# Self-attention phase: rebalancing work between ScalarE and VectorE, and reordering the TensorE, ScalarE and VectorE streams

A Trainium2 kernel in raw Bass, reviewed for correctness before it was run.

## The reference

~~~python
import numpy as np
import jax
import jax.numpy as jnp
def _softmax(x, axis=-1):
    return jax.nn.softmax(x, axis=axis)
def _gelu(x):
    return jax.nn.gelu(x, approximate=True)
def _silu(x):
    return jax.nn.silu(x)
def _sigmoid(x):
    return jax.nn.sigmoid(x)
def _layernorm(x, axis=-1, eps=1e-05):
    m = jnp.mean(x, axis=axis, keepdims=True)
    v = jnp.var(x, axis=axis, keepdims=True)
    return (x - m) / jnp.sqrt(v + eps)
def _scatter_add(tgt, idx, src, axis=0):
    return tgt.at[idx].add(src)
def _segment_sum(src, seg, n):
    return jax.ops.segment_sum(src, seg, n)
kernel_name = 'mk_decoder_preln_d1_seqx_r4_b41b0b'
def setup_inputs(seed: int=0):
    np.random.seed(seed)
    _w = jnp.asarray
    def _rec_inputs():
        import jax
        import jax.numpy as jnp
        _rk = jax.random.key(seed)
        x = 7.22e-05 + 1 * jax.random.normal(jax.random.fold_in(_rk, 1), (2, 512, 512), jnp.float32)
        _lenS = 512 - jax.random.randint(jax.random.fold_in(_rk, 7), (2,), 0, max(1, 512 // 4) + 1, jnp.int32)
        _lenS2 = 1024 - jax.random.randint(jax.random.fold_in(_rk, 8), (2,), 0, max(1, 1024 // 4) + 1, jnp.int32)
        _ctx_2048P = jax.random.normal(jax.random.fold_in(_rk, 11), (2, 16, 512), jnp.float32)
        _ctx_2048c = jax.random.dirichlet(jax.random.fold_in(_rk, 511), 0.3 * jnp.ones((16,), jnp.float32), (2, 1024))
        _ctx_2048t = jnp.einsum('bsk,bkd->bsd', _ctx_2048c, _ctx_2048P)
        _ctx_2048t = _ctx_2048t * jax.lax.rsqrt(jnp.mean(jnp.square(_ctx_2048t)) + 1e-12) * 0.953939
        ctx_2048 = -0.000514642 + 1.00011 * (_ctx_2048t + 0.3 * jax.random.normal(jax.random.fold_in(_rk, 611), (2, 1024, 512), jnp.float32))
        return (x, ctx_2048)
    x, ctx_2048 = _rec_inputs()
    def _L0_attn_setup():
        import jax, jax.numpy as jnp
        import numpy as np
        B, T, HID = (1, 512, 512)
        H = 16
        D = HID // H
        EPS = 1e-05
        def _layer_norm(x, eps=1e-05):
            mu = jnp.mean(x, axis=-1, keepdims=True)
            var = jnp.mean((x - mu) ** 2, axis=-1, keepdims=True)
            return (x - mu) * jax.lax.rsqrt(var + eps)
        def _feature_map(x, gamma, beta):
            return _layer_norm(x * gamma + beta)
        key = jax.random.key(seed)
        ks = jax.random.split(key, 8)
        s = HID ** (-0.5)
        return {'hidden_states': jax.random.normal(ks[0], (B, T, HID), jnp.float32), 'Wq': jax.random.normal(ks[1], (HID, HID), jnp.float32) * s, 'Wk': jax.random.normal(ks[2], (HID, HID), jnp.float32) * s, 'Wv': jax.random.normal(ks[3], (HID, HID), jnp.float32) * s, 'Wo': jax.random.normal(ks[4], (HID, HID), jnp.float32) * s, 'gamma': 1.0 + 0.1 * jax.random.normal(ks[5], (D,), jnp.float32), 'beta': 0.1 * jax.random.normal(ks[6], (D,), jnp.float32)}
    _L0_attn_all = _L0_attn_setup()
    _L0_attn_in = {k: v for k, v in _L0_attn_all.items() if k in ('Wq', 'Wk', 'Wv', 'Wo', 'gamma', 'beta')}
    del _L0_attn_all
    def _L0_xattn_setup():
        import jax, jax.numpy as jnp
        import numpy as np
        D_MODEL = 512
        NUM_HEADS = 16
        HEAD_DIM = D_MODEL // NUM_HEADS
        def _fq_sym(x, axis):
            s = jnp.max(jnp.abs(x), axis=axis, keepdims=True) / 127.0
            s = jnp.maximum(s, 1e-08)
            q = jnp.clip(jnp.round(x / s), -127.0, 127.0) * s
            return x + jax.lax.stop_gradient(q - x)
        def _fq_unsigned(x, axis):
            s = jnp.max(x, axis=axis, keepdims=True) / 255.0
            s = jnp.maximum(s, 1e-08)
            q = jnp.clip(jnp.round(x / s), 0.0, 255.0) * s
            return x + jax.lax.stop_gradient(q - x)
        key = jax.random.key(seed)
        ks = jax.random.split(key, 8)
        B, N, M, C = (2, 512, 128, D_MODEL)
        return {'x': jax.random.normal(ks[0], (B, N, C), jnp.float32), 'cond': jax.random.normal(ks[1], (B, M, C), jnp.float32), 'Wq': jax.random.normal(ks[2], (C, C), jnp.float32) * 0.02, 'bq': jnp.zeros((C,), jnp.float32), 'Wkv': jax.random.normal(ks[3], (C, 2 * C), jnp.float32) * 0.02, 'bkv': jnp.zeros((2 * C,), jnp.float32), 'Wp': jax.random.normal(ks[4], (C, C), jnp.float32) * 0.02, 'bp': jnp.zeros((C,), jnp.float32)}
    _L0_xattn_all = _L0_xattn_setup()
    _L0_xattn_in = {k: v for k, v in _L0_xattn_all.items() if k in ('Wq', 'bq', 'Wkv', 'bkv', 'Wp', 'bp')}
    del _L0_xattn_all
    def _L0_ffn_setup():
        import jax, jax.numpy as jnp
        import numpy as np
        E = 8
        K = 2
        C = 512
        I = 352
        IS = I * 2
        B, T = (2, 512)
        key = jax.random.key(seed)
        ks = jax.random.split(key, 9)
        s = 0.02
        return {'x': jax.random.normal(ks[0], (B, T, C), dtype=jnp.float32), 'gate_w': jax.random.normal(ks[1], (E, C), dtype=jnp.float32) * s, 'w1': jax.random.normal(ks[2], (E, I, C), dtype=jnp.float32) * s, 'w2': jax.random.normal(ks[3], (E, I, C), dtype=jnp.float32) * s, 'w3': jax.random.normal(ks[4], (E, C, I), dtype=jnp.float32) * s, 'sw1': jax.random.normal(ks[5], (IS, C), dtype=jnp.float32) * s, 'sw2': jax.random.normal(ks[6], (IS, C), dtype=jnp.float32) * s, 'sw3': jax.random.normal(ks[7], (C, IS), dtype=jnp.float32) * s}
    _L0_ffn_all = _L0_ffn_setup()
    _L0_ffn_in = {k: v for k, v in _L0_ffn_all.items() if k in ('gate_w', 'w1', 'w2', 'w3', 'sw1', 'sw2', 'sw3')}
    del _L0_ffn_all
    return {'x': x, 'ctx_2048': ctx_2048, 'L0_attn_Wq': _L0_attn_in['Wq'], 'L0_attn_Wk': _L0_attn_in['Wk'], 'L0_attn_Wv': _L0_attn_in['Wv'], 'L0_attn_Wo': _L0_attn_in['Wo'], 'L0_attn_gamma': _L0_attn_in['gamma'], 'L0_attn_beta': _L0_attn_in['beta'], 'L0_xattn_Wq': _L0_xattn_in['Wq'], 'L0_xattn_bq': _L0_xattn_in['bq'], 'L0_xattn_Wkv': _L0_xattn_in['Wkv'], 'L0_xattn_bkv': _L0_xattn_in['bkv'], 'L0_xattn_Wp': _L0_xattn_in['Wp'], 'L0_xattn_bp': _L0_xattn_in['bp'], 'L0_ffn_gate_w': _L0_ffn_in['gate_w'], 'L0_ffn_w1': _L0_ffn_in['w1'], 'L0_ffn_w2': _L0_ffn_in['w2'], 'L0_ffn_w3': _L0_ffn_in['w3'], 'L0_ffn_sw1': _L0_ffn_in['sw1'], 'L0_ffn_sw2': _L0_ffn_in['sw2'], 'L0_ffn_sw3': _L0_ffn_in['sw3']}
def reference(x, ctx_2048, L0_attn_Wq, L0_attn_Wk, L0_attn_Wv, L0_attn_Wo, L0_attn_gamma, L0_attn_beta, L0_xattn_Wq, L0_xattn_bq, L0_xattn_Wkv, L0_xattn_bkv, L0_xattn_Wp, L0_xattn_bp, L0_ffn_gate_w, L0_ffn_w1, L0_ffn_w2, L0_ffn_w3, L0_ffn_sw1, L0_ffn_sw2, L0_ffn_sw3):
    import jax
    import jax.numpy as jnp
    def _L0_attn_ref(hidden_states, Wq, Wk, Wv, Wo, gamma, beta):
        import jax, jax.numpy as jnp
        import numpy as np
        B, T, HID = (1, 512, 512)
        H = 16
        D = HID // H
        EPS = 1e-05
        def _layer_norm(x, eps=1e-05):
            mu = jnp.mean(x, axis=-1, keepdims=True)
            var = jnp.mean((x - mu) ** 2, axis=-1, keepdims=True)
            return (x - mu) * jax.lax.rsqrt(var + eps)
        def _feature_map(x, gamma, beta):
            return _layer_norm(x * gamma + beta)
        b, t, _ = hidden_states.shape
        q = (hidden_states @ Wq.T).reshape(b, t, H, D)
        k = (hidden_states @ Wk.T).reshape(b, t, H, D)
        v = (hidden_states @ Wv.T).reshape(b, t, H, D)
        q = _feature_map(q, gamma, beta)
        k = _feature_map(k, gamma, beta)
        q = q * D ** (-0.5)
        attn = jnp.einsum('bqhd,bkhd->bhqk', q, k) ** 2
        mask = jnp.tril(jnp.ones((t, t), dtype=bool))
        attn = jnp.where(mask, attn, 0.0)
        o = jnp.einsum('bhqk,bkhd->bqhd', attn, v)
        z = jnp.sum(attn, axis=-1)
        o = o / (jnp.swapaxes(z, 1, 2)[..., None] + EPS)
        o = o.reshape(b, t, H * D)
        return o @ Wo.T
    def _L0_xattn_ref(x, cond, Wq, bq, Wkv, bkv, Wp, bp):
        import jax, jax.numpy as jnp
        import numpy as np
        D_MODEL = 512
        NUM_HEADS = 16
        HEAD_DIM = D_MODEL // NUM_HEADS
        def _fq_sym(x, axis):
            s = jnp.max(jnp.abs(x), axis=axis, keepdims=True) / 127.0
            s = jnp.maximum(s, 1e-08)
            q = jnp.clip(jnp.round(x / s), -127.0, 127.0) * s
            return x + jax.lax.stop_gradient(q - x)
        def _fq_unsigned(x, axis):
            s = jnp.max(x, axis=axis, keepdims=True) / 255.0
            s = jnp.maximum(s, 1e-08)
            q = jnp.clip(jnp.round(x / s), 0.0, 255.0) * s
            return x + jax.lax.stop_gradient(q - x)
        B, N, C = x.shape
        H, hd = (NUM_HEADS, HEAD_DIM)
        q = (x @ Wq + bq).reshape(1, B * N, H, hd)
        kv = (cond @ Wkv + bkv).reshape(1, -1, 2, H, hd)
        k, v = (kv[:, :, 0], kv[:, :, 1])
        scale = 1.0 / np.sqrt(hd).astype(np.float32)
        q = jnp.transpose(q * scale, (0, 2, 1, 3))
        k = jnp.transpose(k, (0, 2, 1, 3))
        v = jnp.transpose(v, (0, 2, 1, 3))
        q = _fq_sym(q, axis=-1)
        k = _fq_sym(k, axis=-1)
        v = _fq_sym(v, axis=2)
        attn = jnp.einsum('bhqd,bhkd->bhqk', q, k)
        attn = jax.nn.softmax(attn.astype(jnp.float32), axis=-1)
        attn = _fq_unsigned(attn, axis=-1)
        out = jnp.einsum('bhqk,bhkd->bhqd', attn, v)
        out = jnp.transpose(out, (0, 2, 1, 3)).reshape(B, N, C)
        return out @ Wp + bp
    def _L0_ffn_ref(x, gate_w, w1, w2, w3, sw1, sw2, sw3):
        import jax, jax.numpy as jnp
        import numpy as np
        E = 8
        K = 2
        C = 512
        I = 352
        IS = I * 2
        B, T = (2, 512)
        Bq, Tq, Cq = x.shape
        xf = x.reshape(-1, Cq)
        logits = xf @ gate_w.T
        probs = jax.nn.softmax(logits.astype(jnp.float32), axis=-1)
        topk_p, topk_i = jax.lax.top_k(probs, K)
        comb = (jax.nn.one_hot(topk_i, E, dtype=jnp.float32) * topk_p[..., None]).sum(axis=1).astype(x.dtype)
        h1 = jnp.einsum('nc,eic->eni', xf, w1)
        h2 = jnp.einsum('nc,eic->eni', xf, w2)
        h = jax.nn.silu(h1) * h2
        eo = jnp.einsum('eni,eci->enc', h, w3)
        y = jnp.einsum('enc,ne->nc', eo, comb).reshape(Bq, Tq, Cq)
        sh = jax.nn.silu(xf @ sw1.T) * (xf @ sw2.T) @ sw3.T
        return y + sh.reshape(Bq, Tq, Cq)
    x = x + _L0_attn_ref(_layernorm(x, axis=-1), L0_attn_Wq, L0_attn_Wk, L0_attn_Wv, L0_attn_Wo, L0_attn_gamma, L0_attn_beta)
    x = x + _L0_xattn_ref(_layernorm(x, axis=-1), ctx_2048, L0_xattn_Wq, L0_xattn_bq, L0_xattn_Wkv, L0_xattn_bkv, L0_xattn_Wp, L0_xattn_bp)
    x = x + _L0_ffn_ref(_layernorm(x, axis=-1), L0_ffn_gate_w, L0_ffn_w1, L0_ffn_w2, L0_ffn_w3, L0_ffn_sw1, L0_ffn_sw2, L0_ffn_sw3)
    return x
_drawn_inputs = setup_inputs
def setup_inputs(seed=0):
    import zlib
    import numpy as np
    out = dict(_drawn_inputs(seed))
    spreads = {'L0_xattn_bq': (0.0, 0.8), 'L0_xattn_bkv': (0.0, 0.1), 'L0_xattn_bp': (0.0, 0.1)}
    factors = {'L0_xattn_Wq': 7.973,
     'L0_ffn_gate_w': 5.63,
     'L0_ffn_w1': 4.838,
     'L0_ffn_w2': 4.734,
     'L0_ffn_w3': 4.749,
     'L0_ffn_sw1': 4.129,
     'L0_ffn_sw2': 4.053,
     'L0_ffn_sw3': 4.039}
    for name, (base, spread) in spreads.items():
        noise = np.random.default_rng([zlib.crc32(name.encode()), seed]).standard_normal(out[name].shape)
        drawn = base * np.exp(spread * noise) if base else spread * noise
        out[name] = jnp.asarray(drawn.astype(out[name].dtype))
    for name, factor in factors.items():
        out[name] = (out[name] * factor).astype(out[name].dtype)
    return out
~~~

## The kernel before

This version passed the check below.

Parts that the change does not touch are left out, as marked.

~~~python
from contextlib import ExitStack
from math import log
import concourse.bass as bass
from concourse import mybir
F32 = mybir.dt.float32
F32R = mybir.dt.float32r
BF16 = mybir.dt.bfloat16
F16 = mybir.dt.float16
I16 = mybir.dt.int16
U32 = mybir.dt.uint32
I32 = mybir.dt.int32
ALU = mybir.AluOpType
ACT = mybir.ActivationFunctionType
AX_X = mybir.AxisListType.X
ABSMAX = bass.bass_isa.ReduceOp.absmax
P = 128
B, S, C = 2, 512, 512
TOKENS = B * S
TT = TOKENS // P
H, D = 16, 32
CK = C // P
HG = C // P
GH = P // D
BT = S // P
KEYS = 2 * 1024
KT = KEYS // P
LN_EPS = 1e-05
ATT_EPS = 1e-05
MAGIC = 12582912.0
QMAX = 127.0
PMAX = 255.0
LN_PMAX = log(PMAX)
Q_FLOOR = 1e-08
def row_halves(ap, n):
    return ap.rearrange("p (n w) -> p n w", n=n)
def constants(nc, ctx):
    def sb(name, shape, dt):
        return ctx.enter_context(nc.sbuf_tensor(name, shape, dt))
# ... lines 39 to 44 left out
    made = ctx.enter_context(nc.semaphore("const_made"))
# ... lines 46 to 61 left out
Z_TURNS = [("z", 0), ("z", 1), ("z", 2), ("q", 0), ("k", 0), ("z", 3), ("q", 1), ("k", 1), ("z", 4), ("q", 2), ("k", 2),
           ("z", 5), ("q", 3), ("k", 3), ("q", 4), ("k", 4), ("z", 6), ("z", 7), ("q", 5), ("k", 5), ("q", 6), ("k", 6),
           ("q", 7), ("k", 7)]
RING = 6
PARTS = 3
def turn_of(what, n):
    return Z_TURNS.index((what, n))
def self_attention(nc, x_dram, w_dram, gamma_dram, beta_dram, wkv_dram, wkv_in, stage, x_res, ident, mask, minus_half,
                   slots_dram):
    with ExitStack() as ctx:
        def sb(name, shape, dt):
            return ctx.enter_context(nc.sbuf_tensor(name, shape, dt))
        def psum(name, shape, dt):
            return ctx.enter_context(nc.psum_tensor(name, shape, dt))
        made = []
        def sem(name):
            made.append(ctx.enter_context(nc.semaphore("sa_" + name)))
# ... lines 79 to 95 left out
        vsum = sb("sa_vsum", [P, 2, 2 * H], F32)
        root = sb("sa_root", [P, 2, 2 * H], F32)
        rsq = sb("sa_rsq", [P, 2, 2 * H], F32)
        qT = sb("sa_qT", [P, HG, S], F32)
        kT = sb("sa_kT", [P, HG, S], F32)
        v = sb("sa_v", [P, TT, C], F32)
        ones = sb("sa_ones", [P, D], F32)
        zero = sb("sa_zero", [P, C], F32)
        eps = sb("sa_eps", [P, 2], F32)
        rec = sb("sa_rec", [P, S], F32)
        num_sb = sb("sa_num", [P, S], F32)
        o32 = sb("sa_o32", [P, S], F32)
        oT_hi = sb("sa_oT_hi", [P, HG, S], F32R)
        oT_lo = sb("sa_oT_lo", [P, HG, S], F32R)
        tb = [psum(f"sa_tb{i}", [P, 512], F32) for i in range(2)]
        pj = [psum(f"sa_pj{i}", [P, 512], F32) for i in range(2)]
# ... lines 112 to 144 left out
        nd_read = sem("nd_read")
        o32_ok = sem("o32_ok")
        ohi_ok = sem("ohi_ok")
        olo_ok = sem("olo_ok")
        out_ok = sem("out_ok")
# ... lines 150 to 152 left out
        STEPS = HG * PARTS
# ... lines 154 to 159 left out
        ROUNDS = [slice(0, 1), slice(1, 2), slice(2, 4), slice(4, 6), slice(6, TT)]
# ... lines 161 to 167 left out
        def _(sp):
# ... lines 169 to 183 left out
            sp.dma_start(slots_dram.rearrange("(u p) c -> p u c", p=P),
                         zero[:, :].unsqueeze(1).broadcast_to([P, RUNS, C])).then_inc(slots_zero, 16)
            sp.wait_ge(av_ok, B * HG * BT)
            wkv = wkv_dram.rearrange("(k p) n -> p k n", p=P)
            for m in range(2):
# ... lines 189 to 191 left out
        def _(pool):
            pool.memset(ones[:, :], 1.0).then_inc(made_ok, 1)
            pool.memset(eps[:, 0:1], ATT_EPS * D).then_inc(made_ok, 1)
            pool.memset(eps[:, 1:2], ATT_EPS).then_inc(made_ok, 1)
            pool.memset(zero[:, :], 0.0).then_inc(made_ok, 1)
            def power(r):
# ... lines 198 to 209 left out
            def low_out(n):
                pool.wait_ge(ohi_ok, n + 1)
                pool.tensor_tensor(oT_lo[:, n % HG, :], o32[:, :], oT_hi[:, n % HG, :].bitcast(F32),
                                   ALU.subtract).then_inc(olo_ok, 1)
            for r in range(4):
# ... lines 215 to 217 left out
            power(4)
            for n in range(B * HG):
                if n == HG:
                    low_out(n - 1)
                for kt in range(BT):
                    mask_tile(n, kt)
                if n % HG:
                    low_out(n - 1)
            low_out(B * HG - 1)
        @block.scalar
        def _(act):
            nc.scalar.dma_start(gam[:, :], gamma_dram.partition_broadcast(P)).then_inc(gb_in, 16)
            nc.scalar.dma_start(bet[:, :], beta_dram.partition_broadcast(P)).then_inc(gb_in, 16)
            def high_weights(m, i):
                if m < 2:
                    act.wait_ge(gamma_ok, 2 * m + i + 1)
                else:
                    act.wait_ge(w_in[m + 1], 16)
                nc.scalar.copy(w_hi[:, m, 2 * i:2 * i + 2, :], halves(m)[i]).then_inc(w_hi_ok, 1)
            def high_wo():
                act.wait_ge(w_in[4], 16)
                nc.scalar.copy(w_hi[:, 3, :, :], w_raw[:, 3, :, :]).then_inc(w_hi_ok, 1)
            def read_z(n):
                act.wait_ge(zT_ok, n + 1)
                nc.scalar.copy(row_halves(z_hi[:, n % 2, :, :].rearrange("p k n -> p (k n)"), CK),
                               row_halves(tb[turn_of("z", n) % 2][:, :], CK)).then_inc(zhi_ok, 1)
            def read_v(n):
                act.wait_ge(qkv_ok, 3 * n + 3)
                nc.scalar.copy(v[:, n, :], pj[(3 * n + 2) % 2][:, :]).then_inc(v_read, 1)
            def read_qkT(n):
                for i, (what, dst) in enumerate((("q", qT), ("k", kT))):
                    act.wait_ge(qkT_ok, 2 * n + i + 1)
                    nc.scalar.copy(dst[:, :, n % BT * P:(n % BT + 1) * P],
                                   row_halves(tb[turn_of(what, n) % 2][:, :], HG)).then_inc(qkT_read, 1)
            def square_features(n):
                act.wait_ge(c_ok, n + 1)
                nc.scalar.activation(sq[:, n % 2, :, :], y[:, n % 2, :, :], ACT.Square).then_inc(sq_ok, 1)
            def roots(n):
                act.wait_ge(vs_ok, n + 1)
                nc.scalar.activation(root[:, n % 2, 0:H], vsum[:, n % 2, 0:H], ACT.Sqrt, bias=eps[:, 0:1])
                nc.scalar.activation(root[:, n % 2, H:2 * H], vsum[:, n % 2, H:2 * H], ACT.Sqrt, bias=eps[:, 1:2],
                                     scale=1.0 / D).then_inc(root_ok, 1)
            def squares(n):
                for part in range(PARTS):
                    if n:
                        act.wait_ge(av_ok, (n - 1) * BT + (BT if part == PARTS - 1 else part + 1))
                    cols = slice(part * P, S) if part < PARTS - 1 else slice(0, 3 * P)
                    for j in range(GH):
                        use = (n * PARTS + part) * GH + j
                        act.wait_ge(s_ok, use + 1)
                        nc.scalar.activation(att[:, part, j, cols], ring[use % RING][:, cols], ACT.Square).then_inc(att_ok, 1)
            def high_out(n):
                act.wait_ge(o32_ok, n + 1)
                nc.scalar.copy(oT_hi[:, n % HG, :], o32[:, :]).then_inc(ohi_ok, 1)
            act.wait_ge(made_ok, 3)
            read_z(0)
            high_weights(0, 0)
            high_weights(0, 1)
            high_weights(1, 0)
            high_weights(1, 1)
            high_weights(2, 0)
            high_weights(2, 1)
            read_z(1)
            for n in range(4):
                if n >= 1:
                    read_z(n + 1)
                read_v(n)
                if n >= 1:
                    read_qkT(n - 1)
                square_features(n)
                roots(n)
                if n == 0:
                    high_wo()
            read_z(5)
            read_v(4)
            read_qkT(3)
            squares(0)
            square_features(4)
            squares(1)
            high_out(0)
            roots(4)
            squares(2)
            high_out(1)
            squares(3)
            high_out(2)
            read_qkT(4)
            read_z(6)
            high_out(3)
            read_v(5)
            square_features(5)
            roots(5)
            read_z(7)
            read_v(6)
            read_qkT(5)
            square_features(6)
            roots(6)
            read_v(7)
            read_qkT(6)
            square_features(7)
            roots(7)
            read_qkT(7)
            for n in range(HG, 2 * HG):
                squares(n)
                if n > HG:
                    high_out(n - 1)
            high_out(2 * HG - 1)
        @block.vector
        def _(v_):
            links = [0]
            def link(ins):
                links[0] += 1
                ins.then_inc(dve, 1)
                v_.wait_ge(dve, links[0])
            def statistics(r):
                tiles = ROUNDS[r]
                v_.wait_ge(x_in[r], 16)
                for t in range(tiles.start, tiles.stop):
                    link(nc.vector.bn_stats(stats[:, t % 2, :], x_res[:, t, :]))
                    link(nc.vector.bn_aggr(mv[:, t, :], stats[:, t % 2, :]))
                nc.vector.tensor_scalar(ve[:, tiles], mv[:, tiles, 1], LN_EPS, None, ALU.add).then_inc(ve_ok, 1)
            def norm(n):
                v_.wait_ge(rstd_ok, round_of(n) + 1)
                if n >= 2:
                    v_.wait_ge(zT_ok, n - 1)
                nc.vector.tensor_scalar(z[:, n % 2, :], x_res[:, n, :], mv[:, n, 0:1], rstd[:, n:n + 1],
                                        ALU.subtract, ALU.mult).then_inc(z_ok, 1)
            def low_z(n):
                v_.wait_ge(zhi_ok, n + 1)
                nc.vector.tensor_tensor(z_lo[:, n % 2, :, :], row_halves(tb[turn_of("z", n) % 2][:, :], CK),
                                        z_hi[:, n % 2, :, :].bitcast(F32), ALU.subtract).then_inc(zlo_ok, 1)
            def by_gamma(m, i):
                v_.wait_ge(w_in[i if m == 0 else 2], 16)
                nc.vector.tensor_tensor(halves(m)[i], halves(m)[i], gam[:, :].unsqueeze(1).broadcast_to([P, 2, C]),
                                        ALU.mult).then_inc(gamma_ok, 1)
            def low_weights(m, i):
                v_.wait_ge(w_hi_ok, 2 * m + i + 1)
                nc.vector.tensor_tensor(w_lo[:, m, 2 * i:2 * i + 2, :], halves(m)[i],
                                        w_hi[:, m, 2 * i:2 * i + 2, :].bitcast(F32), ALU.subtract).then_inc(w_lo_ok, 1)
            def add_beta(n):
                if n >= 2:
                    v_.wait_ge(qkT_ok, 2 * (n - 1))
                for i in range(2):
                    v_.wait_ge(qkv_ok, 3 * n + i + 1)
                    nc.vector.tensor_tensor(y[:, n % 2, i * H:(i + 1) * H, :].rearrange("p h d -> p (h d)"),
                                            pj[(3 * n + i) % 2][:, :], bet[:, :], ALU.add).then_inc(qk_read, 1)
            def centre(n):
                v_.wait_ge(qk_read, 2 * n + 2)
                link(nc.vector.tensor_reduce(msum[:, n % 2, :], y[:, n % 2, :, :], AX_X, ALU.add))
                nc.vector.scalar_tensor_tensor(out=y[:, n % 2, :, :],
                                               in0=msum[:, n % 2, :].unsqueeze(2).broadcast_to([P, 2 * H, D]),
                                               scalar=-1.0 / D, in1=y[:, n % 2, :, :],
                                               op0=ALU.mult, op1=ALU.add).then_inc(c_ok, 1)
            def variances(n):
                v_.wait_ge(sq_ok, n + 1)
                nc.vector.tensor_reduce(vsum[:, n % 2, :], sq[:, n % 2, :, :], AX_X, ALU.add).then_inc(vs_ok, 1)
            def finish_features(n):
                v_.wait_ge(root_ok, n + 1)
                link(nc.vector.reciprocal(rsq[:, n % 2, :], root[:, n % 2, :]))
                nc.vector.tensor_tensor(y[:, n % 2, :, :], y[:, n % 2, :, :],
                                        rsq[:, n % 2, :].unsqueeze(2).broadcast_to([P, 2 * H, D]),
                                        ALU.mult).then_inc(n_ok, 1)
            def take_sums(n):
                v_.wait_ge(av_ok, BT * (n + 1))
                if n:
                    v_.wait_ge(o32_ok, n)
                nc.vector.tensor_scalar(rec[:, :], den[:, :], ATT_EPS, None, ALU.add).then_inc(nd_read, 1)
                nc.vector.tensor_copy(num_sb[:, :], num[:, :]).then_inc(nd_read, 1)
            def divide(n):
                v_.wait_ge(nd_read, 2 * n + 2)
                link(nc.vector.reciprocal(rec[:, :], rec[:, :]))
                if n:
                    v_.wait_ge(olo_ok, n)
                nc.vector.tensor_tensor(o32[:, :], num_sb[:, :], rec[:, :], ALU.mult).then_inc(o32_ok, 1)
            def add_out(n):
                v_.wait_ge(out_ok, n + 1)
                nc.vector.tensor_tensor(x_res[:, n, :], x_res[:, n, :], out_bank(n)[:, :], ALU.add).then_inc(out_read, 1)
            statistics(0)
            norm(0)
            v_.wait_ge(gb_in, 32)
            by_gamma(0, 0)
            by_gamma(0, 1)
            low_z(0)
            low_weights(0, 0)
            low_weights(0, 1)
            statistics(1)
            by_gamma(1, 0)
            by_gamma(1, 1)
            norm(1)
            low_weights(1, 0)
            low_weights(1, 1)
            low_weights(2, 0)
            low_weights(2, 1)
            low_z(1)
            add_beta(0)
            statistics(2)
            centre(0)
            norm(2)
            variances(0)
            for n in range(1, 5):
                low_z(n + 1)
                if n + 2 < 7:
                    norm(n + 2)
                add_beta(n)
                finish_features(n - 1)
                centre(n)
                if n == 1:
                    statistics(3)
                if n == 3:
                    statistics(4)
                if n < 4:
                    variances(n)
            take_sums(0)
            variances(4)
            divide(0)
            take_sums(1)
            divide(1)
            finish_features(4)
            take_sums(2)
            divide(2)
            take_sums(3)
            low_z(6)
            norm(7)
            divide(HG - 1)
            add_beta(5)
            centre(5)
            variances(5)
            low_z(7)
            add_beta(6)
            finish_features(5)
            centre(6)
            variances(6)
            add_beta(7)
            finish_features(6)
            centre(7)
            variances(7)
            finish_features(7)
            for n in range(BT):
                add_out(n)
            for n in range(HG, 2 * HG):
                take_sums(n)
                divide(n)
            for n in range(BT, TT):
                add_out(n)
        @block.tensor
        def _(pe):
            def project(out, hi, lo, m, count, chunks=range(CK), first=False):
                for k in chunks:
                    if first and k % 2 == 0:
                        pe.wait_ge(w_lo_ok, 2 * m + k // 2 + 1)
                    for i, (a, w) in enumerate(((hi, w_hi), (lo, w_hi), (hi, w_lo))):
                        ins = nc.tensor.matmul(out, a(k), w[:, m, k, :], start=(k == 0 and i == 0),
                                               stop=(k == CK - 1 and i == 2))
                if k == CK - 1:
                    ins.then_inc(count, 1)
            def bank_free(what, n):
                turn = turn_of(what, n)
                if turn >= 2:
                    what, n = Z_TURNS[turn - 2]
                    if what == "z":
                        pe.wait_ge(zlo_ok, n + 1)
                    else:
                        pe.wait_ge(qkT_read, 2 * n + (what == "k") + 1)
            def transpose_z(n):
                pe.wait_ge(z_ok, n + 1)
# ... lines 482 to 486 left out
            def transpose_qk(n):
                pe.wait_ge(n_ok, n + 1)
                for i, what in enumerate("qk"):
                    bank_free(what, n)
                    for g in range(HG):
                        ins = nc.tensor.transpose(
                            tb[turn_of(what, n) % 2][:, g * P:(g + 1) * P],
                            y[:, n % 2, i * H + g * GH:i * H + (g + 1) * GH, :].rearrange("p h d -> p (h d)"),
                            ident[:, :])
                    ins.then_inc(qkT_ok, 1)
            def project_qkv(n, ms=range(3)):
                pe.wait_ge(zlo_ok, n + 1)
                for m in ms:
# ... lines 500 to 506 left out
            def scores(step):
                n, part = step // PARTS, step % PARTS
                hg = n % HG
                if step * GH + GH > RING:
                    pe.wait_ge(att_ok, step * GH + GH - RING)
# ... lines 512 to 517 left out
                        if kt != 2:
                            ins.then_inc(s_ok, 1)
            def values(step):
                n, part = step // PARTS, step % PARTS
                b, hg = n // HG, n % HG
                if part == 0 and hg:
                    pe.wait_ge(nd_read, 2 * n)
                for kt in ((0,), (1,), (2, 3))[part]:
                    pe.wait_ge(masked, n * BT + kt + 1)
                    for j in range(GH):
                        rows = slice(D * j, D * (j + 1))
                        nc.tensor.matmul(num[rows, kt * P:S], v[:, b * BT + kt, (hg * GH + j) * D:(hg * GH + j + 1) * D],
                                         spread(kt, j), start=(kt == 0), stop=(kt == BT - 1))
                    for j in range(GH):
                        rows = slice(D * j, D * (j + 1))
                        ins = nc.tensor.matmul(den[rows, kt * P:S], ones[:, :], spread(kt, j),
                                               start=(kt == 0), stop=(kt == BT - 1))
                    ins.then_inc(av_ok, 1)
            def attention(b, tiles):
                first, end = b * STEPS, (b + 1) * STEPS
                pe.wait_ge(qkT_read, 2 * BT * (b + 1))
                pe.wait_ge(zlo_ok, min(TT, BT * (b + 1) + 2))
                if b:
                    pe.wait_ge(out_read, BT - 1)
                scores(first)
                scores(first + 1)
                pe.wait_ge(v_read, tiles)
                pe.wait_ge(qk_read, 2 * tiles)
                if b:
                    output(BT - 1, range(HG))
                    pe.wait_ge(out_read, BT)
                for step in range(first, end):
                    if step + 2 < end:
                        scores(step + 2)
                    values(step)
            def output(n, groups):
                t = n % BT
                project(out_bank(n)[:, :], lambda k: oT_hi[:, k, t * P:(t + 1) * P], lambda k: oT_lo[:, k, t * P:(t + 1) * P],
                        3, out_ok, groups)
            pe.wait_ge(made_ok, 3)
            transpose_z(0)
            project_qkv(0, [0])
            transpose_z(1)
            project_qkv(0, [1, 2])
            for n in range(1, 5):
                transpose_z(n + 1)
                project_qkv(n)
                transpose_qk(n - 1)
            attention(0, BT + 1)
            transpose_qk(4)
            pe.wait_ge(att_ok, STEPS * GH)
            transpose_z(6)
            pe.wait_ge(nd_read, 2 * HG)
            project_qkv(5)
            transpose_z(7)
            project_qkv(6)
            transpose_qk(5)
            project_qkv(7)
            transpose_qk(6)
            pe.wait_ge(olo_ok, HG)
            pe.wait_ge(wo_lo_ok, CK)
            for n in range(BT - 1):
                output(n, range(HG))
            transpose_qk(7)
            attention(1, TT)
            pe.wait_ge(att_ok, 2 * STEPS * GH)
            pe.wait_ge(olo_ok, 2 * HG - 1)
            for n in range(BT, TT):
                output(n, range(HG - 1))
            pe.wait_ge(olo_ok, 2 * HG)
            for n in range(BT, TT):
                output(n, [HG - 1])
            pe.wait_ge(out_read, TT)
    return [s.num for s in made]
LOOP_TILES = 4
BLOCK_TILES = 2
BLOCKS = LOOP_TILES // BLOCK_TILES
def there(n, count):
    return not isinstance(n, int) or 0 <= n < count
def at_least(n, first):
    return not isinstance(n, int) or n >= first
def wkv_place(stage):
    return stage[:, KT - 2 * CK:KT, :].rearrange("p (k m) c -> p k (m c)", k=CK)
def normalise_statistics(v_, nc, x_res, stats, mv, ve, chain, ve_ok):
    for t in range(TT):
        nc.vector.bn_stats(stats[:, t, :], x_res[:, t, :]).then_inc(chain, 1)
    v_.wait_ge(chain, TT)
    for t in range(TT):
        nc.vector.bn_aggr(mv[:, t, :], stats[:, t, :]).then_inc(chain, 1)
    v_.wait_ge(chain, 2 * TT)
    nc.vector.tensor_scalar(ve[:, :], mv[:, :, 1], LN_EPS, None, ALU.add).then_inc(ve_ok, 1)
def context_keys_values(nc, ctxT_dram, wkv_in, wq_dram, wq_raw, wq_in, bkv_dram, k_parts, v_raw, v_top,
                        x_res, mv, rstd, minus_half, ident_bf):
    with ExitStack() as ctx:
        def sb(name, shape, dt):
            return ctx.enter_context(nc.sbuf_tensor(name, shape, dt))
        def psum(name, shape, dt):
            return ctx.enter_context(nc.psum_tensor(name, shape, dt))
        def sem(name):
            return ctx.enter_context(nc.semaphore("ck_" + name))
# ... lines 618 to 667 left out
        TURNS = KT // LOOP_TILES
        LAG = 4
# ... lines 670 to 724 left out
        def _(act):
            for m in range(2):
                act.wait_ge(w_in[m], 16)
                nc.scalar.copy(w_hi[:, :, m * C:(m + 1) * C], w_raw[:, :, m * C:(m + 1) * C]).then_inc(whi_ok, 1)
                if m == 0:
                    act.wait_ge(raw_in[0], 16)
                    nc.scalar.copy(c_hi[:, 0, :, :], raw_tile(0)).then_inc(chi_ok, 1)
            def step_of(t, n, turn):
                u = t % 2
                if there(n, KT) and not (isinstance(n, int) and n == 0):
                    if t % BLOCK_TILES == 0:
                        act.wait_ge(raw_in[t // BLOCK_TILES], 16 * turn + 16)
                    if at_least(n, 2):
                        act.wait_ge(v_ok, n - 1)
                    nc.scalar.copy(c_hi[:, u, :, :], raw_tile(t)).then_inc(chi_ok, 1)
                if there(n - 4, KT):
                    act.wait_ge(tr_ok, n - 3)
                    nc.scalar.copy(k_parts[0:3 * D, :, bass.ds((n - 4) * P, P)], tr[u][:, :, :]).then_inc(tr_read, 1)
                if there(n - 2, KT):
                    act.wait_ge(kq_ok, n - 1)
                    nc.scalar.copy(parts[:, u, :, 0, :], kq[:, :, :]).then_inc(hi_ok, 1)
                    act.wait_ge(rest_ok, n - 1)
                    nc.scalar.copy(parts[:, u, :, 1, :], rest[:, u, :, :]).then_inc(mid_ok, 1)
            tiles(act, step_of)
        @block.vector
        def _(v_):
            def per_head(x):
                return x.unsqueeze(2).broadcast_to([P, H, D])
            LINKS = 4
# ... lines 754 to 830 left out
HALF = KEYS // 2
HKT = KT // 2
def cross_queries(nc, w_raw, w_in, bq_dram, x_res, mv, rstd, q_int, q_step, q_nstep, v_raw, v_int, v_step,
                  ident, ident_bf):
    scale = float(D) ** -0.5
    with ExitStack() as ctx:
        def sb(name, shape, dt):
            return ctx.enter_context(nc.sbuf_tensor(name, shape, dt))
        def psum(name, shape, dt):
            return ctx.enter_context(nc.psum_tensor(name, shape, dt))
        def sem(name):
            return ctx.enter_context(nc.semaphore("cq_" + name))
# ... lines 843 to 874 left out
        LAG = 3
        halves = (slice(0, CK // 2), slice(CK // 2, CK))
        V_TILES = KT // TT
# ... lines 878 to 898 left out
        def _(act):
            act.wait_ge(w_in, 16)
            for m in range(2):
                nc.scalar.copy(w_hi[:, halves[m], :], w_raw[:, halves[m], :]).then_inc(whi_ok, 1)
            def step_of(t, n):
                if there(n, TT):
                    act.wait_ge(zT_ok, n + 1)
                    if at_least(n, 2):
                        act.wait_ge(pq_ok, n - 1)
                    nc.scalar.copy(z_hi[:, t, :, :], row_halves(tz[t][:, :], CK)).then_inc(zhi_ok, 1)
                if there(n - 2, TT):
                    act.wait_ge(q1_ok, n - 1)
                    nc.scalar.copy(q3[:, t, :, :, :],
                                   q1[:, t, :, :].unsqueeze(2).broadcast_to([P, H, 3, D])).then_inc(q3_ok, 1)
                if there(n - 3, TT):
                    act.wait_ge(tq_ok, n - 2)
                    nc.scalar.copy(q_int[0:3 * D, bass.ds(n - 3, 1), :, :].rearrange("p a h n -> p (a h) n"),
                                   tq[1 - t][:, :, :]).then_inc(tq_read, 1)
            tiles(act, step_of)
        @block.vector
        def _(v_):
            def per_head(x):
                return x[:, :].unsqueeze(2).broadcast_to([P, H, D])
            LINKS = 4
# ... lines 923 to 1005 left out
def cross_scores(nc, k_parts, v_int, q_int, q_step, q_nstep, o_raw, z_sum, wp_dram, bp_dram, wp, ident16):
    with ExitStack() as ctx:
        def sb(name, shape, dt):
            return ctx.enter_context(nc.sbuf_tensor(name, shape, dt))
        def psum(name, shape, dt):
            return ctx.enter_context(nc.psum_tensor(name, shape, dt))
        def sem(name):
            return ctx.enter_context(nc.semaphore("cs_" + name))
# ... lines 1014 to 1044 left out
        UNITS = TT * H
# ... lines 1046 to 1070 left out
        def _(act):
            def keep_sums(t, n):
                act.wait_ge(ea_ok, n)
                nc.scalar.copy(z_sum[:, t, :, :], z_now[:, :, :]).then_inc(act_tile, 1)
                act.wait_ge(act_tile, 2 * t + 2)
            def step(t, h, n):
# ... lines 1077 to 1079 left out
                if h == 0:
                    if at_least(n, H):
                        keep_sums(t - 1, n)
                    nc.scalar.copy(step_now[:, :], q_step[:, t, :]).then_inc(act_tile, 1)
                    act.wait_ge(act_tile, 2 * t + 1)
                for half, s, made, used in ((1, s_b, eb_ok, tb_ok), (0, s_a[u], ea_ok, ta_ok)):
# ... lines 1086 to 1093 left out
                if at_least(n, 2):
                    act.wait_ge(av_ok, n - 1)
                nc.scalar.copy(pT[:, u, HKT:KT, :], tp[:, :, :].bitcast(I16)).then_inc(rb_ok, 1)
            units(act, step)
            keep_sums(TT - 1, UNITS)
# ... lines 1099 to 1180 left out
def cross_output(nc, x_res, mv, rstd, o_raw, z_sum, v_step, w_hi, w_lo, bias, ident, minus_half, used):
    with ExitStack() as ctx:
        def sb(name, shape, dt):
            return ctx.enter_context(nc.sbuf_tensor(name, shape, dt))
        def psum(name, shape, dt):
            return ctx.enter_context(nc.psum_tensor(name, shape, dt))
        def sem(name):
            return ctx.enter_context(nc.semaphore("co_" + name))
# ... lines 1189 to 1198 left out
        oT_ok = sem("oT_ok")
        ohi_ok = sem("ohi_ok")
        olo_ok = sem("olo_ok")
        xb_ok = sem("xb_ok")
# ... lines 1203 to 1213 left out
        def _(act):
            def step_of(n, t):
                if n < TT:
                    act.wait_ge(oT_ok, n + 1)
                    if n >= 2:
                        act.wait_ge(y_ok, n - 1)
                    nc.scalar.copy(o_hi[:, t, :, :], row_halves(to[t][:, :], CK)).then_inc(ohi_ok, 1)
            tiles(step_of)
        @block.gpsimd
# ... lines 1223 to 1236 left out
        def _(v_):
# ... lines 1238 to 1248 left out
            def step_of(n, t):
                if n + 1 < TT:
                    scale(n + 1)
                if n < TT:
                    v_.wait_ge(ohi_ok, n + 1)
                    nc.vector.tensor_tensor(o_lo[:, t, :, :], row_halves(to[t][:, :], CK), o_hi[:, t, :, :].bitcast(F32),
                                            ALU.subtract).then_inc(olo_ok, 1)
# ... lines 1256 to 1288 left out
def cross_attention(nc, wq, bq, ctxT, wkv_in, bkv, wp, bp, v_raw, x_res, mv, rstd, ident, minus_half, ident16, ident_bf, used):
    with ExitStack() as ctx:
        def sb(name, shape, dt):
            return ctx.enter_context(nc.sbuf_tensor(name, shape, dt))
# ... lines 1293 to 1297 left out
        wq_in = ctx.enter_context(nc.semaphore("wq_in"))
# ... lines 1299 to 1313 left out
E_N, I_W = 8, 352
SHARED_W = 2 * I_W
SHARED = -(-SHARED_W // P)
GROUP = 2
FIRST = 2 * GROUP
RAW = 3
HALF_T = TOKENS // 2
TOP = 2
RUNS = TOKENS * TOP // P + E_N - 1
UP_W = CK * 2 * I_W
DN = -(-I_W // P)
EXPERT_W = UP_W + DN * C
LATE = 1
LAST_RUN = [min(TOKENS // P * (e + 1), RUNS - E_N + e + 1) - 1 for e in range(E_N)]
def run_rows(dram, u):
    return dram[u * P:(u + 1) * P, :]
def feed_forward(nc, gate_dram, rank_dram, starts_dram, w_dram, experts_dram, slots_dram, y_dram, out_dram, x_res, mv,
                 rstd, ident, mask):
    with ExitStack() as ctx:
        def sb(name, shape, dt):
            return ctx.enter_context(nc.sbuf_tensor(name, shape, dt))
        def psum(name, shape, dt):
            return ctx.enter_context(nc.psum_tensor(name, shape, dt))
        def sem(name):
            return ctx.enter_context(nc.semaphore("ff_" + name))
        with ExitStack() as first_room:
            def first(name, shape, dt):
                return first_room.enter_context(nc.sbuf_tensor(name, shape, dt))
# ... lines 1342 to 1372 left out
        with ExitStack() as last_room:
            def last(name, shape, dt):
                return last_room.enter_context(nc.sbuf_tensor(name, shape, dt))
# ... lines 1376 to 1473 left out
        HALVES = 2 * FIRST
        SUMS = TT * (FIRST // GROUP)
# ... lines 1476 to 1517 left out
        def _(act):
            def split_up(c):
                act.wait_ge(w_in[c % RAW], 16 * (c // RAW + 1))
                if 2 <= c < FIRST:
                    act.wait_ge(h2_ok, 2 * c - 2)
                nc.scalar.copy(up_hi(c).rearrange("p a k n -> p (a k n)"), raw(c)[:, 0:2 * C]).then_inc(uhi_ok, 1)
            def split_down(c):
                nc.scalar.copy(dn_hi(c), raw(c)[:, 2 * C:3 * C]).then_inc(dhi_ok, 1)
            def hidden(c):
                for b in range(2):
# ... lines 1528 to 1530 left out
                    act.wait_ge(g_ok, n + 1)
                    nc.scalar.copy(h_hi(c)[:, b * HALF_T:(b + 1) * HALF_T], g(c)[:, b, :]).then_inc(hhi_ok, 1)
            def turned(u):
                act.wait_ge(zgT_ok, u + 1)
                if u >= 2:
                    act.wait_ge(h2_ok, HALVES + u - 1)
                nc.scalar.copy(zgT[:, u % 2, :, :], row_halves(pc[1][:, :], CK)).then_inc(zgT_read, 1)
            def result(u):
                act.wait_ge(y_ok, SUMS + u + 1)
                if u >= 2:
                    act.wait_ge(y_out[u % 2], 16 * (u // 2))
                nc.scalar.copy(yv[:, u % 2, :], py[u % 2][:, :]).then_inc(y_read, 1)
            for t in range(TT):
                act.wait_ge(zT_ok, t + 1)
                nc.scalar.copy(zT_hi[:, :, t * P:(t + 1) * P], row_halves(tz[t % 2][:, :], CK)).then_inc(zhi_ok, 1)
                if t == TT // 2:
                    split_up(0)
            act.wait_ge(small_in, 48)
            nc.scalar.copy(g_hi[:, :, :], g_raw[:, :, :]).then_inc(ghi_ok, 1)
            split_up(1)
            hidden(0)
            split_down(0)
            for b in range(2):
                act.wait_ge(lgT_ok, b + 1)
                nc.scalar.copy(lgT[:, b * HALF_T:(b + 1) * HALF_T], pc[b][0:E_N, :]).then_inc(lgT_read, 1)
            split_up(2)
            hidden(1)
# ... lines 1558 to 1921 left out
def decoder_layer(nc, x, ctxT, wq, wk, wv, wo, gamma, beta, cwq, cbq, cwkv, cbkv, cwp, cbp,
                  gate, rank, starts, weights, experts, out):
    with ExitStack() as ctx:
        x_res, (ident, mask, minus_half, ident16, ident_bf) = constants(nc, ctx)
        slots_dram = nc.dram_tensor("slots", (RUNS * P, C), F32).ap()
        y_dram = nc.dram_tensor("run_y", (RUNS * P, C), F32).ap()
        mv = ctx.enter_context(nc.sbuf_tensor("mv", [P, TT, 2], F32))
        rstd = ctx.enter_context(nc.sbuf_tensor("rstd", [P, TT], F32))
        wkv_in = [ctx.enter_context(nc.semaphore(f"wkv_in{m}")) for m in range(2)]
        with nc.sbuf_tensor("stage", [P, KT, C], F32) as stage:
# ... lines 1932 to 1936 left out
def _arrays(inputs):
# ... lines 1938 to 1940 left out
    a = {
# ... lines 1942 to 1944 left out
        "gamma": np.tile(f("L0_attn_gamma"), H)[None], "beta": np.tile(f("L0_attn_beta"), H)[None],
# ... lines 1946 to 1949 left out
        "rank": np.tile(np.arange(E_N, 0, -1, dtype=np.float32), TT)[None],
# ... lines 1951 to 1964 left out
def kernel(**inputs):
# ... lines 1966 to 1970 left out
    for name, a in _arrays(inputs).items():
        arrays[f"in_{name}_dram"] = a
        args.append(nc.dram_tensor(f"in_{name}_dram", a.shape, mybir.dt.from_np(a.dtype), kind="ExternalInput").ap())
    args.append(nc.dram_tensor("out_dram", (TOKENS, C), F32, kind="ExternalOutput").ap())
# ... lines 1975 to 1978 left out
~~~

## The change

The change takes the float32r rounding of the attention output off ScalarE and puts it on VectorE, directly behind the division that makes `o32`, so ScalarE can run its score squares back to back. The wait on `o32_ok` moves with it from `take_sums` into `divide`. A small early ScalarE copy of `eps` warms the engine up. On TensorE, the projection of tile 1 is issued before the transpose of tile 2, so the projections follow one another sooner, and `finish_features(4)` moves behind the third division.

~~~diff
--- before.py
+++ after.py
@@ -265,12 +265,10 @@
                     for j in range(GH):
                         use = (n * PARTS + part) * GH + j
                         act.wait_ge(s_ok, use + 1)
                         nc.scalar.activation(att[:, part, j, cols], ring[use % RING][:, cols], ACT.Square).then_inc(att_ok, 1)
-            def high_out(n):
-                act.wait_ge(o32_ok, n + 1)
-                nc.scalar.copy(oT_hi[:, n % HG, :], o32[:, :]).then_inc(ohi_ok, 1)
             act.wait_ge(made_ok, 3)
+            nc.scalar.copy(root[:, 0, 0:2], eps[:, :])
             read_z(0)
             high_weights(0, 0)
             high_weights(0, 1)
             high_weights(1, 0)
@@ -293,17 +291,13 @@
             read_qkT(3)
             squares(0)
             square_features(4)
             squares(1)
-            high_out(0)
+            squares(2)
             roots(4)
-            squares(2)
-            high_out(1)
             squares(3)
-            high_out(2)
             read_qkT(4)
             read_z(6)
-            high_out(3)
             read_v(5)
             square_features(5)
             roots(5)
             read_z(7)
@@ -317,11 +311,8 @@
             roots(7)
             read_qkT(7)
             for n in range(HG, 2 * HG):
                 squares(n)
-                if n > HG:
-                    high_out(n - 1)
-            high_out(2 * HG - 1)
         @block.vector
         def _(v_):
             links = [0]
             def link(ins):
@@ -377,18 +368,18 @@
                                         rsq[:, n % 2, :].unsqueeze(2).broadcast_to([P, 2 * H, D]),
                                         ALU.mult).then_inc(n_ok, 1)
             def take_sums(n):
                 v_.wait_ge(av_ok, BT * (n + 1))
-                if n:
-                    v_.wait_ge(o32_ok, n)
                 nc.vector.tensor_scalar(rec[:, :], den[:, :], ATT_EPS, None, ALU.add).then_inc(nd_read, 1)
                 nc.vector.tensor_copy(num_sb[:, :], num[:, :]).then_inc(nd_read, 1)
             def divide(n):
                 v_.wait_ge(nd_read, 2 * n + 2)
                 link(nc.vector.reciprocal(rec[:, :], rec[:, :]))
                 if n:
                     v_.wait_ge(olo_ok, n)
                 nc.vector.tensor_tensor(o32[:, :], num_sb[:, :], rec[:, :], ALU.mult).then_inc(o32_ok, 1)
+                v_.wait_ge(o32_ok, n + 1)
+                nc.vector.tensor_copy(oT_hi[:, n % HG, :], o32[:, :]).then_inc(ohi_ok, 1)
             def add_out(n):
                 v_.wait_ge(out_ok, n + 1)
                 nc.vector.tensor_tensor(x_res[:, n, :], x_res[:, n, :], out_bank(n)[:, :], ALU.add).then_inc(out_read, 1)
             statistics(0)
@@ -430,11 +421,11 @@
             variances(4)
             divide(0)
             take_sums(1)
             divide(1)
-            finish_features(4)
             take_sums(2)
             divide(2)
+            finish_features(4)
             take_sums(3)
             low_z(6)
             norm(7)
             divide(HG - 1)
@@ -558,9 +549,12 @@
             transpose_z(0)
             project_qkv(0, [0])
             transpose_z(1)
             project_qkv(0, [1, 2])
-            for n in range(1, 5):
+            project_qkv(1)
+            transpose_z(2)
+            transpose_qk(0)
+            for n in range(2, 5):
                 transpose_z(n + 1)
                 project_qkv(n)
                 transpose_qk(n - 1)
             attention(0, BT + 1)
~~~

## The check

The check is the build for the chip, then a run in the instruction-level simulator with its race detector on. The run must end, and the outputs must be finite and agree with the reference within bounds. The ways it can end:

A. it passes
B. a data race: two accesses to the same memory (SBUF, PSUM or DRAM) that nothing orders, a PSUM bank conflict among them
C. a semaphore race: a wait that different increments can meet, or an increment or clear that is not ordered with a wait and can change what the wait sees
D. deadlock or hang: instructions wait on each other for ever, whether the build finds the cycle, the simulator stops, or the run times out
E. NaN or inf turns up in an output or on the way
F. wrong values: finite, but they differ from the reference by more than the check allows
G. a read of memory that was never written or still holds another tile's data, or an access out of bounds
H. the build refuses the kernel: no space, an operand or instruction that the hardware rules do not allow, or a check of the builder such as low-precision accumulation
I. the chip stops the program with an error

## The review, before the run

**Moved rounding (`divide`, `low_out`).**
- `divide(n)` writes `o32`, waits `o32_ok >= n + 1`, copies into `oT_hi`, and raises `ohi_ok`. That is one increment per n, as before, so `pool.wait_ge(ohi_ok, n + 1)` still counts correctly.
- The next write of `o32` waits `olo_ok >= n`. That follows `low_out(n-1)`, which follows the copy, so the reuse is ordered.
- `take_sums(n)` lost its `o32_ok` wait. VectorE now passes that same wait inside `divide(n-1)` before it reaches `take_sums(n)`, so `rec` and `num_sb` stay protected.
- `oT_hi[:, 0]` is rewritten at n = 4. VectorE has by then passed `add_out(3)`, which waits for `out_ok` 4, so the first batch's output matmuls have finished reading.

**Warm-up copy.**
- `nc.scalar.copy(root[:, 0, 0:2], eps[:, :])` runs after `made_ok >= 3`, which covers both `eps` memsets.
- `roots(0)` overwrites the same columns after `vs_ok >= 1`. VectorE reaches that only after `low_z(0)`, which waits for the `zhi_ok` raised by the ScalarE copy that follows. It is ordered.

**Middle of the phase.**
- `squares(2)` before `roots(4)` is safe. It needs `av_ok` up to 8 and the scores through step 8. Those come from values of n = 1 and from `scores(8)`, which is issued before `values(6)`.
- `divide(1)` needs `low_out(0)`, which follows the masks of n = 1. `divide(2)` needs `low_out(1)`, which follows the masks of n = 2. Neither `low_out` depends on `roots(4)`.
- `finish_features(4)` waits `root_ok >= 5`, and ScalarE provides it after `squares(2)`. TensorE needs `n_ok` 5 only after `attention(0)`. No cycle here.

**TensorE start, the least trusted place.** The order is now `project_qkv(0, [1, 2])`, `project_qkv(1)`, `transpose_z(2)`, `transpose_qk(0)`. The `tb` turns z2, q0, k0 keep their order, so bank parity is fine. The `pj` banks are another matter.

Products go to `pj[(3n + m) % 2]`, as `add_beta` and `read_v` show. For tile 1:
- q1 is product 3 in `pj[1]`, after k0 has been read (`qk_read` 2).
- k1 is product 4 in `pj[0]`, after v0 has been read (`v_read` 1).
- v1 is product 5 in `pj[1]`, the bank q1 occupies. It must wait until q1 has been read, which is `qk_read >= 3`.

The wait itself is in lines not shown, but the two-bank rotation requires it, and the earlier version passed the race detector.

The third `qk_read` comes from `add_beta(1)` on VectorE. The VectorE loop, unchanged, starts its trip n = 1 with `low_z(n + 1)`, then `norm(n + 2)`, then `add_beta(n)`.
- `low_z(2)` waits `zhi_ok >= 3`.
- ScalarE's `read_z(2)` raises that after `act.wait_ge(zT_ok, n + 1)`, which is `zT_ok >= 3`.
- Only `transpose_z(2)` raises `zT_ok` to 3, and it now stands behind all of `project_qkv(1)` in TensorE's in-order stream.

So the three engines block one another:
- TensorE stops before v1, waiting for `qk_read` 3, with the count at 2.
- VectorE stops at `low_z(2)`, waiting for `zhi_ok` 3, with the count at 2.
- ScalarE stops at `read_z(2)`, waiting for `zT_ok` 3, with the count at 2.

No other instruction raises any of these semaphores. In the old order `transpose_z(2)` came before `project_qkv(1)`, so `low_z(2)` could finish and `add_beta(1)` could free `pj[1]`. The VectorE order was not changed to match. Were the bank wait absent, the result would be a race on `pj[1]` instead.

**Numerics and operands.** `tensor_copy` from F32 to F32R on VectorE replaces the ScalarE copy. `low_out` subtracts whatever was actually stored, so the high and low parts still sum correctly. The shapes agree, and VectorE already writes F32R tiles (`z_lo`, `w_lo`).

Chances: A 3%, B 2%, C 1%, D 92%, E 0%, F 1%, G 0%, H 1%, I 0%.

Forecast: D.

## The result

The version deadlocked.

~~~text
DeadlockException: Deadlock detected!
simulate(): machine quiescent with 54 timeline(s) still parked — deadlock:
  core 0 I-111: parked on SemWait { wait: SyncWait { sync_type: semaphore, id: 119, ant_name: Some("sa_ve_ok"), wait_mode: sem_ge_imm, wait_value: Some(4), wait_reg: None }, receive_overhead_ns: 35 }
  core 0 I-113: parked on DeviceAcquire { device: Engine { engine: Pool, component: WAIT_STAGE }, role: OTHER, parts: DeviceParts { mask: 65535, mode: 0 } }
  core 0 I-115: parked on DeviceAcquire { device: Engine { engine: Pool, component: WAIT_STAGE }, role: OTHER, parts: DeviceParts { mask: 65535, mode: 0 } }
  core 0 I-117: parked on DeviceAcquire { device: Engine { engine: Pool, component: WAIT_STAGE }, role: OTHER, parts: DeviceParts { mask: 65535, mode: 0 } }
  core 0 I-119: parked on DeviceAcquire { device: Engine { engine: Pool, component: WAIT_STAGE }, role: OTHER, parts: DeviceParts { mask: 65535, mode: 0 } }
  core 0 I-121: parked on DeviceAcquire { device: Engine { engine: Pool, component: WAIT_STAGE }, role: OTHER, parts: DeviceParts { mask: 65535, mode: 0 } }
  core 0 I-123: parked on DeviceAcquire { device: Engine { engine: Pool, component: WAIT_STAGE }, role: OTHER, parts: DeviceParts { mask: 65535, mode: 0 } }
  core 0 I-125: parked on DeviceAcquire { device: Engine { engine: Pool, component: WAIT_STAGE }, role: OTHER, parts: DeviceParts { mask: 65535, mode: 0 } }
  core 0 I-127: parked on DeviceAcquire { device: Engine { engine: Pool, component: WAIT_STAGE }, role: OTHER, parts: DeviceParts { mask: 65535, mode: 0 } }
  core 0 I-135: parked on DeviceAcquire { device: Engine { engine: Pool, component: ISSUE_QUEUE }, role: OTHER, parts: DeviceParts { mask: 65535, mode: 0 } }
  core 0 I-234: parked on SemWait { wait: SyncWait { sync_type: semaphore, id: 122, ant_name: Some("sa_zT_ok"), wait_mode: sem_ge_imm, wait_value: Some(3), wait_reg: None }, receive_overhead_ns: 8 }
  core 0 I-236: parked on DeviceAcquire { device: Engine { engine: Activation, component: WAIT_STAGE }, role: OTHER, parts: DeviceParts { mask: 65535, mode: 0 } }
  core 0 I-238: parked on DeviceAcquire { device: Engine { engine: Activation, component: WAIT_STAGE }, role: OTHER, parts: DeviceParts { mask: 65535, mode: 0 } }
  core 0 I-240: parked on DeviceAcquire { device: Engine { engine: Activation, component: WAIT_STAGE }, role: OTHER, parts: DeviceParts { mask: 65535, mode: 0 } }
  core 0 I-242: parked on DeviceAcquire { device: Engine { engine: Activation, component: WAIT_STAGE }, role: OTHE
~~~

## The repair

A later version passed the same check. Against the failing version:

~~~diff
--- before.py
+++ after.py
@@ -399,22 +399,26 @@
             low_weights(2, 0)
             low_weights(2, 1)
             low_z(1)
             add_beta(0)
             statistics(2)
             centre(0)
             norm(2)
             variances(0)
             for n in range(1, 5):
-                low_z(n + 1)
-                if n + 2 < 7:
+                if n > 1:
+                    low_z(n + 1)
+                if 1 < n < 5:
                     norm(n + 2)
                 add_beta(n)
+                if n == 1:
+                    low_z(2)
+                    norm(3)
                 finish_features(n - 1)
                 centre(n)
                 if n == 1:
                     statistics(3)
                 if n == 3:
                     statistics(4)
                 if n < 4:
                     variances(n)
             take_sums(0)
@@ -544,20 +548,21 @@
             def output(n, groups):
                 t = n % BT
                 project(out_bank(n)[:, :], lambda k: oT_hi[:, k, t * P:(t + 1) * P], lambda k: oT_lo[:, k, t * P:(t + 1) * P],
                         3, out_ok, groups)
             pe.wait_ge(made_ok, 3)
             transpose_z(0)
             project_qkv(0, [0])
             transpose_z(1)
             project_qkv(0, [1, 2])
-            project_qkv(1)
+            project_qkv(1, [0, 1])
             transpose_z(2)
+            project_qkv(1, [2])
             transpose_qk(0)
             for n in range(2, 5):
                 transpose_z(n + 1)
                 project_qkv(n)
                 transpose_qk(n - 1)
             attention(0, BT + 1)
             transpose_qk(4)
             pe.wait_ge(att_ok, STEPS * GH)
             transpose_z(6)
~~~

## Which parts matter

Each of these was run through the same check:

- only the part of the repair at lines 408 to 412 (from `low_z(n + 1)`) of the failing version: passed the check
- only the part of the repair at lines 553 to 555 (from `project_qkv(1)`) of the failing version: passed the check

## Why

**The fault.** TensorE's start now reads `project_qkv(1)`, `transpose_z(2)`, `transpose_qk(0)`. Before the change, the trip n = 1 of its loop ran `transpose_z(n + 1)` before `project_qkv(n)`. VectorE's loop was left as it was.

**The banks.** The product of matrix m for tile n goes to `pj[(3 * n + m) % 2]`, as `add_beta` and `read_v` show. For tile 1, q is product 3 in `pj[1]`, k is product 4 in `pj[0]`, and v is product 5, in `pj[1]` again. The v product can start only when `add_beta(1)` has read q, which is the third `qk_read`. The wait itself stands in lines left out, so this value is inferred.

**Code order on each engine.**
- TensorE: the v product of tile 1, then `transpose_z(2)`.
- ScalarE: `read_z(2)` opens trip n = 1, with `act.wait_ge(zT_ok, n + 1)`, so it needs 3.
- VectorE, trip n = 1: `low_z(2)`, `norm(3)`, `add_beta(1)`, then later `statistics(3)`.

**Who waits for whom.** TensorE's v product waits for `add_beta(1)`, which stands behind `low_z(2)` on VectorE. `low_z(2)` waits for `zhi_ok` 3, which `read_z(2)` raises. `read_z(2)` waits for `zT_ok` 3, which `transpose_z(2)` raises, and that stands behind the v product on TensorE. The cycle is closed.

**The message.** I-234 is parked on `sa_zT_ok` at 3. Two visible waits ask for that value: `read_z(2)` and `norm(4)`. `norm(4)` belongs to VectorE's trip n = 2, after `statistics(3)`. But I-111 is parked on `sa_ve_ok` at 4, and `statistics(3)` gives the fourth increment. VectorE therefore never got that far, and I-234 is `read_z(2)`. The Pool and Activation lines parked on a wait stage or issue queue are instructions held up on those two engines.

**The repair.** Two parts were run alone, and each passed.
- Lines 553 to 555 split the projection: `project_qkv(1, [0, 1])`, `transpose_z(2)`, `project_qkv(1, [2])`. `transpose_z(2)` no longer stands behind v, so `read_z(2)`, `low_z(2)` and `add_beta(1)` follow, and v gets its bank. The pass also shows that q and k of tile 1 may stay ahead of the transpose, which leaves v as the blocked product.
- Lines 408 to 412 put `add_beta(1)` ahead of `low_z(2)` and `norm(3)`. q and k then free their banks without needing `zT_ok` 3, so v runs, and `transpose_z(2)` after it.

Either part alone is a cure. Each removes one edge of the cycle by reordering, and no wait is dropped. Neither is needed beside the other for this check. Within the VectorE part, the move of `norm(3)` looks incidental: it waits for `zT_ok` 2, which `transpose_z(1)` has already raised, and for `rstd_ok` of a round whose statistics are done. A version with only `low_z(2)` moved was not run.

The other changed lines are not involved: the rounding moved into `divide`, the removed `high_out`, the warm-up copy, the ScalarE reordering and the move of `finish_features(4)`. Both single-part runs kept them all and passed.

**Not settled.** The printed message is cut off before any TensorE or VectorE wait, so their exact parked instructions are not shown. The wording of the bank wait in `project_qkv` is not shown either.

## On a chip

It would hang on a chip too, because three engines' in-order streams hold semaphore waits that none of them can ever meet. This rests on the code, with TensorE's bank wait inferred, and on the Trainium skill's page "Debugging Trainium Hangs", which names an unsatisfiable set of semaphore waits as a cause of kernel hangs. No chip run is shown.

## The review in hindsight

The review was right, and the deciding step was to number the `pj` products of tile 1 and find that v reuses q's bank: "It must wait until q1 has been read, which is `qk_read >= 3`." It then looked for the instruction that gives the third `qk_read` and found `add_beta(1)` behind `low_z(2)` in a VectorE loop that had not changed. Following `zhi_ok` and `zT_ok` back to `transpose_z(2)` closed the cycle.

The `zT_ok` value of 3 that it predicted for ScalarE is the one in the message. The two single-part runs confirm the v product and the VectorE order as two edges of the cycle.

The bank wait was inferred from the rotation and from the earlier pass, and the review said so. It also stated that a missing wait would have meant a race instead.

One sentence is loose: "No other instruction raises any of these semaphores." Other calls of `add_beta`, `read_z` and `transpose_z` do raise them, but the earlier ones are already counted and the later ones stand behind the blocked ones. The conclusion is unaffected.

## What to carry to other kernels

When work is reordered on one engine, list what now stands behind each of its blocking waits, and follow each wanted increment through the other engines' unchanged streams. Count buffer rotation by product number: with two banks and three products per tile, the third product needs the first one read, so a whole tile cannot be issued ahead of something that the first product's reader stands behind in its own stream. Splitting the moved group at the reused bank, or moving the reader earlier, were each enough here.
